# A change to a kernel

A Trainium2 kernel in raw Bass. Each change is traced through the code before it is run; then its result is given, and at the end why.

## The inputs

From the reference program:

~~~python
kernel_name = 'mk_cond_seq_d1_seqx_r4_e78fef'
_drawn_inputs = setup_inputs
def setup_inputs(seed: int=0):
    np.random.seed(seed)
    _w = jnp.asarray
    def _rec_inputs():
        import jax
        import jax.numpy as jnp
        _rk = jax.random.key(seed)
        x = -0.0002928 + 1 * jax.random.normal(jax.random.fold_in(_rk, 1), (32, 64, 256), jnp.float32)
        _lenS = 64 - jax.random.randint(jax.random.fold_in(_rk, 7), (32,), 0, max(1, 64 // 4) + 1, jnp.int32)
        _lenS2 = 64 - jax.random.randint(jax.random.fold_in(_rk, 8), (32,), 0, max(1, 64 // 4) + 1, jnp.int32)
        itok_B_0_7 = jax.random.randint(jax.random.fold_in(_rk, 11), (32,), 0, 8, jnp.int32)
        return (x, itok_B_0_7)
    x, itok_B_0_7 = _rec_inputs()
    def _L0_cond_setup():
        import jax, jax.numpy as jnp
        import numpy as np
        E, H, I = (8, 256, 1024)
        B, S = (4, 256)
        LN_EPS = 1e-12
        key = jax.random.key(seed)
        ks = jax.random.split(key, 8)
        x = jax.random.normal(ks[0], (B, S, H), dtype=jnp.float32)
        expert_idx = jax.random.randint(ks[1], (B,), 0, E, dtype=jnp.int64)
        Wi = jax.random.normal(ks[2], (E, H, I), dtype=jnp.float32) * 0.02
        bi = jnp.zeros((E, I), dtype=jnp.float32)
        Wo = jax.random.normal(ks[3], (E, I, H), dtype=jnp.float32) * 0.02
        bo = jnp.zeros((E, H), dtype=jnp.float32)
        gamma = jnp.ones((E, H), dtype=jnp.float32)
        beta = jnp.zeros((E, H), dtype=jnp.float32)
        return {'input_tensor': x, 'expert_idx': expert_idx, 'Wi': Wi, 'bi': bi, 'Wo': Wo, 'bo': bo, 'gamma': gamma, 'beta': beta}
    _L0_cond_all = _L0_cond_setup()
    _L0_cond_in = {k: v for k, v in _L0_cond_all.items() if k in ('Wi', 'bi', 'Wo', 'bo', 'gamma', 'beta')}
    del _L0_cond_all
    return {'x': x, 'itok_B_0_7': itok_B_0_7, 'L0_cond_Wi': _L0_cond_in['Wi'], 'L0_cond_bi': _L0_cond_in['bi'], 'L0_cond_Wo': _L0_cond_in['Wo'], 'L0_cond_bo': _L0_cond_in['bo'], 'L0_cond_gamma': _L0_cond_in['gamma'], 'L0_cond_beta': _L0_cond_in['beta']}
def setup_inputs(seed=0):
    import zlib
    import numpy as np
    out = dict(_drawn_inputs(seed))
    spreads = {'L0_cond_bi': (0.0, 0.1),
     'L0_cond_bo': (0.0, 0.1),
     'L0_cond_gamma': (1.0, 0.2),
     'L0_cond_beta': (0.0, 0.1)}
    factors = {}
    for name, (base, spread) in spreads.items():
        noise = np.random.default_rng([zlib.crc32(name.encode()), seed]).standard_normal(out[name].shape)
        drawn = base * np.exp(spread * noise) if base else spread * noise
        out[name] = jnp.asarray(drawn.astype(out[name].dtype))
    for name, factor in factors.items():
        out[name] = (out[name] * factor).astype(out[name].dtype)
    return out
~~~

## The kernel

This version passes the check below. Lines that stand in the diff are not repeated here, as marked.

~~~python
from contextlib import ExitStack
import concourse.bass as bass
from concourse import mybir
FP32 = mybir.dt.float32
FP32R = mybir.dt.float32r
I32 = mybir.dt.int32
ALU = mybir.AluOpType
ACT = mybir.ActivationFunctionType
P = 128
LN_EPS = 1e-12
# ... lines 11 to 34 stand in the diff
            return ctx.enter_context(nc.sbuf_tensor(name, shape, dt))
        def pb(name, shape, dt=FP32):
# ... lines 37 to 52 stand in the diff
        gamma_bc = sb("gamma_bc", [P, E, H])
        beta_bc = sb("beta_bc", [P, E, H])
        ident = sb("ident", [P, P])
        r = sb("r", [P, H])
        centred = sb("centred", [P, H])
        stats = sb("stats", [P, 6])
        meanvar = sb("meanvar", [P, 2])
        var_eps = sb("var_eps", [P, 1])
        minus_half = sb("minus_half", [P, 1])
        rstd = sb("rstd", [P, 1])
        scratch = sb("scratch", [P, 1])
# ... lines 64 to 103 stand in the diff
        ranked = sem("ranked")
        permuted = sem("permuted")
        table_ready = sem("table_ready")
# ... lines 107 to 112 stand in the diff
        h_hi_done = sem("h_hi_done")
        h_lo_done = sem("h_lo_done")
        h_used = sem("h_used")
        x_biased = sem("x_biased")
        sums_free = sem("sums_free")
        ln_step = sem("ln_step")
        var_ready = sem("var_ready")
        rstd_ready = sem("rstd_ready")
        y_ready = sem("y_ready")
# ... lines 122 to 128 stand in the diff
            eng.dma_start(wo_in[:, e % 2, :, :], Wo[e, :, :].rearrange("(c p) n -> p c n", p=P)).then_inc(wo_loaded[e % 2], 16)
        def load_rows(eng, dst, src, e0, e1, done):
            eng.dma_start(dst[:, e0:e1, :].rearrange("p e h -> p (e h)"),
                          src[e0:e1, :].rearrange("e h -> (e h)").partition_broadcast(P)).then_inc(done, 16)
# ... lines 133 to 208 stand in the diff
                begin = stop
                if e + 2 < E:
                    load_wi(sp, e + 2)
# ... lines 212 to 226 stand in the diff
            nc.gpsimd.memset(ones[:, :], 1.0).then_inc(const_step, 1)
            nc.gpsimd.memset(ident[:, :], 0.0).then_inc(const_step, 1)
            nc.gpsimd.memset(minus_half[:, :], -0.5).then_inc(const_step, 1)
            pool.wait_ge(const_step, 6)
            nc.gpsimd.affine_select(out=before[:, :], in_=ones[:, :], compare_op=ALU.is_gt, fill=0.0, base=0,
                                    pattern=[[1, B]], channel_multiplier=-1).then_inc(const_step, 1)
# ... lines 233 to 292 stand in the diff
            for e in range(E):
                begin = ends_of[e - 1] if e else 0
# ... lines 295 to 300 stand in the diff
                    act.nop()
                with act.Else():
                    act.nop()
# ... lines 304 to 315 stand in the diff
            def chain(ins):
                steps[0] += 1
                ins.then_inc(sort_step, 1)
                dve.wait_ge(sort_step, steps[0])
            dve.wait_ge(idx_loaded, 16)
# ... lines 321 to 473 stand in the diff
                    with pe.If(last_begin < begin):
                        second_product(n, e - 1)
                    with pe.Else():
                        pe.nop()
            for e in range(E):
# ... lines 479 to 488 stand in the diff
                            second_product_of_last_expert(j, e)
                            pe.nop()
                    pe.nop()
                with pe.Else():
                    second_product_of_last_expert(begin, e)
                    pe.nop()
            last_begin, begin = begin, end
            second_product_of_last_expert(begin, E)
INPUTS = ["x", "itok_B_0_7", "L0_cond_Wi", "L0_cond_bi", "L0_cond_Wo", "L0_cond_bo", "L0_cond_gamma", "L0_cond_beta"]
def kernel(**inputs):
    import numpy as np
    import concourse.bacc as bacc
    from concourse.bass_utils import run_bass_kernel_spmd
    nc = bacc.Bacc("TRN2", target_bir_lowering=False, num_devices=1)
    arrays, args = {}, []
    for name in INPUTS:
        a = np.ascontiguousarray(inputs[name])
        arrays[name + "_dram"] = a
        args.append(nc.dram_tensor(name + "_dram", a.shape, mybir.dt.from_np(a.dtype), kind="ExternalInput").ap())
    y = nc.dram_tensor("y_dram", inputs["x"].shape, FP32, kind="ExternalOutput").ap()
    expert_ffn(nc, *args, y)
    result = run_bass_kernel_spmd(nc, [arrays], core_ids=[0])
    return result.results[0]["y_dram"]
~~~

## The check

Each version is built for the chip and then run in the instruction-level simulator with its race detector on. The run must end, and the outputs must be finite and agree with the reference within bounds. A version can fail by a data race, a semaphore race, a deadlock, NaN or inf, wrong values, a read of memory that it has not written, or a refusal by the build. The simulator fills memory that was never written with NaN and refuses most reads of bytes that still belong to an earlier tile. The race detector takes semaphore waits and drains, with what follows from them, as order. Queue order serves between TensorE's matmuls and transposes, except in the row-tile case below; on another engine it does not order a compute instruction's write after an earlier compute instruction's read, whatever the distance. It also counts as data races, when nothing orders them, two engines on one PSUM bank and 32-partition quadrant, reads included; two matmuls from different row tiles of one tiling mode into one bank and quadrant; and two Pool instructions in which different Q7 cores both read or both write the same 16 partitions, the cores being counted from each operand's start partition. A wait on an engine's compute instruction covers its earlier compute instructions. Most reads of SBUF or PSUM bytes last written under another tensor's name are refused, padding included.

## Change 1, to the kernel above

~~~diff
--- before.py
+++ after.py
@@ -11,24 +11,23 @@
 def expert_ffn(nc, x, idx, Wi, bi, Wo, bo, gamma, beta, out):
     B, S, H = x.shape
     E, _, I = Wi.shape
-    PAIR = P // S
+    TILE = P // S
+    QUAD = 2 * TILE
+    N = QUAD * S
     HC, IC = H // P, I // P
-    MAX_BLOCKS = (B + E) // PAIR
-    TILES = MAX_BLOCKS + 2
-    SLOTS_X = TILES * PAIR
-    PEELED = 4
-    OWN = 2
+    MAX_BLOCKS = (B + (QUAD - 1) * E) // QUAD
+    BLOCKS = MAX_BLOCKS + 1
+    STORE_LAG = 4
+    WARM_UP = 12
     PIECES = 4
-    PER = IC // PIECES
-    STORE_LAG = 6
-    WARM_UP = 12
+    PER = 2 * IC // PIECES
     LN_STEPS = 4
-    assert PAIR == 2
+    assert TILE == 2
     T_BEGIN, T_END, T_WORD = 0, E, 2 * E
     SECOND = B
-    VALID = B * B
-    EXPERT = 2 * VALID
-    T_ALL = T_WORD + TILES
+    THERE = (B * B, 2 * B * B)
+    EXPERT = 4 * B * B
+    T_ALL = T_WORD + 2 * BLOCKS
     ctx = ExitStack()
     with ctx:
         def sb(name, shape, dt=FP32):
@@ -37,16 +36,19 @@
             return ctx.enter_context(nc.psum_tensor(name, shape, dt))
         def sem(name):
             return ctx.enter_context(nc.semaphore(name))
-        wi = sb("wi", [P, E, HC, I])
+        wi_in = sb("wi_in", [P, 2, HC, I])
+        wi_hi = sb("wi_hi", [P, 2, HC, I], FP32R)
+        wi_lo = sb("wi_lo", [P, 2, HC, I], FP32R)
         wo_in = sb("wo_in", [P, 2, IC, H])
         wo_hi = sb("wo_hi", [P, 2, IC, H], FP32R)
         wo_lo = sb("wo_lo", [P, 2, IC, H], FP32R)
-        x_in = sb("x_in", [P, 2 + OWN, H])
-        xs = sb("xs", [P, TILES + 1, H])
-        xT = sb("xT", [P, 2, HC, P])
-        h = sb("h", [P, IC, P])
-        h_hi = sb("h_hi", [P, IC, P], FP32R)
-        h_lo = sb("h_lo", [P, IC, P], FP32R)
+        x_in = sb("x_in", [P, 2, 2, H])
+        xs = sb("xs", [P, BLOCKS + 1, 2, H])
+        xT_hi = sb("xT_hi", [P, HC, N], FP32R)
+        xT_lo = sb("xT_lo", [P, HC, N], FP32R)
+        h = sb("h", [P, IC, N])
+        h_hi = sb("h_hi", [P, IC, N], FP32R)
+        h_lo = sb("h_lo", [P, IC, N], FP32R)
         biT = sb("biT", [P, E * IC])
         bi_rows = sb("bi_rows", [E * IC, P])
         bo_bc = sb("bo_bc", [P, E, H])
@@ -64,40 +66,46 @@
         idx_i = sb("idx_i", [B, 1], I32)
         idx_f = sb("idx_f", [B, 1])
         expert_iota = sb("expert_iota", [B, E])
-        slot_iota = sb("slot_iota", [B, SLOTS_X])
+        slot_iota = sb("slot_iota", [B, 2 * TILE * BLOCKS])
         sample_iota = sb("sample_iota", [B, 1])
         before = sb("before", [B, B])
         ones = sb("ones", [B, B])
         onehot = sb("onehot", [B, E])
-        pairs_i = sb("pairs_i", [B, E], I32)
-        halved_i = sb("halved_i", [B, E], I32)
+        padded_i = sb("padded_i", [B, E], I32)
+        blocks_i = sb("blocks_i", [B, E], I32)
         nblocks = sb("nblocks", [B, E])
         ends = sb("ends", [B, 2 * E])
         place = sb("place", [B, E])
         placed = sb("placed", [B, E])
         slot_of = sb("slot_of", [B, 1])
-        code = sb("code", [B, PAIR])
-        perm = sb("perm", [B, SLOTS_X])
+        code = sb("code", [B, TILE])
+        flagged = sb("flagged", [B, 1])
+        perm = sb("perm", [B, 2 * TILE * BLOCKS])
         table = sb("table", [1, T_ALL], I32)
         preact = pb("preact", [P, IC // 2, 512])
         sums_ps = pb("sums_ps", [P, 2, 512])
         xT_ps = pb("xT_ps", [P, 512])
         tab_ps = pb("tab_ps", [P, 512])
-        def xs_row(n):
-            return xs[:, bass.ds(n, 1), :].rearrange("p o h -> p (o h)")
-        def sums(n):
-            return sums_ps[:, bass.ds(n % 2, 1), 0:H].rearrange("p o h -> p (o h)")
+        def xs_rows(n, tile):
+            return xs[:, bass.ds(n, 1), tile, :].rearrange("p o h -> p (o h)")
+        def sums(tile):
+            return sums_ps[:, tile, 0:H]
         def preact_chunk(c):
-            return preact[:, c // 2, (c % 2) * P:(c % 2 + 1) * P]
+            return preact[:, c // 2, (c % 2) * N:(c % 2 + 1) * N]
+        def piece(part, i):
+            tile, half = i // 2, i % 2
+            return part[:, half * PER:(half + 1) * PER, tile * P:(tile + 1) * P]
         idx_loaded = sem("idx_loaded")
         bi_loaded = sem("bi_loaded")
         bo_loaded = sem("bo_loaded")
         rows_loaded = [sem(f"rows_loaded{e}") for e in range(0, E, 2)]
         wi_loaded = [sem(f"wi_loaded{e}") for e in range(E)]
         wo_loaded = [sem(f"wo_loaded{s}") for s in range(2)]
+        wi_hi_done = sem("wi_hi_done")
+        wi_lo_done = sem("wi_lo_done")
         wo_hi_done = sem("wo_hi_done")
         wo_lo_done = sem("wo_lo_done")
-        first_x_loaded = [sem(f"first_x_loaded{t}") for t in range(OWN)]
+        first_x_loaded = sem("first_x_loaded")
         x_loaded = sem("x_loaded")
         const_step = sem("const_step")
         sort_step = sem("sort_step")
@@ -107,6 +115,7 @@
         biT_ps_ready = sem("biT_ps_ready")
         biT_ready = sem("biT_ready")
         xT_ps_ready = sem("xT_ps_ready")
+        xT_hi_done = sem("xT_hi_done")
         xT_ready = sem("xT_ready")
         preact_ready = sem("preact_ready")
         gelu_done = sem("gelu_done")
@@ -122,7 +131,9 @@
         stored = sem("stored")
         block = ctx.enter_context(nc.Block())
         def load_wi(eng, e):
-            eng.dma_start(wi[:, e, :, :], Wi[e, :, :].rearrange("(k p) n -> p k n", p=P)).then_inc(wi_loaded[e], 16)
+            if e >= 2:
+                eng.wait_ge(wi_lo_done, e - 1)
+            eng.dma_start(wi_in[:, e % 2, :, :], Wi[e, :, :].rearrange("(k p) n -> p k n", p=P)).then_inc(wi_loaded[e], 16)
         def load_wo(eng, e):
             if e >= 2:
                 eng.wait_ge(wo_lo_done, e - 1)
@@ -133,76 +144,70 @@
         def load_gamma_beta(eng, e):
             load_rows(eng, gamma_bc, gamma, e, e + 2, rows_loaded[e // 2])
             load_rows(eng, beta_bc, beta, e, e + 2, rows_loaded[e // 2])
-        def own(t):
-            return isinstance(t, int) and t < OWN
-        def x_buffer(t):
-            return 2 + t if own(t) else t % 2
-        def x_rows(t):
-            if isinstance(t, int):
-                return x_in[:, x_buffer(t), :]
-            return x_in[:, bass.ds(x_buffer(t), 1), :].rearrange("p o h -> p (o h)")
-        def load_block(eng, k, halves=range(PAIR)):
-            t = k + 1
-            w = word(eng, t)
-            if not isinstance(k, int) or k >= OWN:
-                eng.wait_ge(x_loaded, k * (16 * PAIR))
-            if not isinstance(k, int) or k > OWN:
-                eng.wait_ge(x_biased, k)
-                eng.wait_ge(xT_ps_ready, k)
-            for half in halves:
-                eng.dma_start(x_rows(t)[half * S:(half + 1) * S, :],
-                              x[bass.ds(sample(w, half), 1), :, :].rearrange("o s h -> (o s) h")).then_inc(
-                                  first_x_loaded[t] if own(t) else x_loaded, 16)
-        def store_half(eng, n, half, b):
+        def is_first(t):
+            return isinstance(t, int) and t == 0
+        def x_tile(t, tile):
+            return x_in[:, 1 if is_first(t) else 0, tile, :]
+        def load_block(eng, t, tiles=(0, 1)):
+            if not isinstance(t, int):
+                eng.wait_ge(x_biased, t * 2)
+                eng.wait_ge(xT_ps_ready, t)
+            for tile in tiles:
+                w = word(eng, t, tile)
+                for half in range(TILE):
+                    eng.dma_start(x_tile(t, tile)[half * S:(half + 1) * S, :],
+                                  x[bass.ds(sample(w, half), 1), :, :].rearrange("o s h -> (o s) h")).then_inc(
+                                      first_x_loaded if is_first(t) else x_loaded, 16)
+        def store_half(eng, n, tile, half, b):
             eng.dma_start(out[bass.ds(b, 1), :, :].rearrange("o s h -> (o s) h"),
-                          xs_row(n)[half * S:(half + 1) * S, :]).then_inc(stored, 16)
+                          xs_rows(n, tile)[half * S:(half + 1) * S, :]).then_inc(stored, 16)
         def entry(eng, at, hi, lo=0):
             return eng.value_load(table[0:1, bass.ds(at, 1)], min_val=lo, max_val=hi)
         def all_blocks(eng):
-            return entry(eng, T_END + E - 1, MAX_BLOCKS, B // PAIR)
-        def word(eng, t, back=0):
-            return entry(eng, t + (T_WORD - back), E * EXPERT - 1)
+            return entry(eng, T_END + E - 1, MAX_BLOCKS, B // QUAD)
+        def word(eng, t, tile, back=0):
+            return entry(eng, t * 2 + (T_WORD + tile - 2 * back), E * EXPERT - 1)
         def sample(w, half):
             return w // SECOND % B if half else w % B
-        def second_there(w):
-            return w // VALID % 2 > 0
         def expert(eng, w):
             return eng.snap(w // EXPERT)
+        def store_tile(eng, n, tile, w):
+            for half in range(TILE):
+                with eng.If(w // THERE[half] % 2 > 0):
+                    store_half(eng, n, tile, half, sample(w, half))
+                with eng.Else():
+                    eng.nop()
         def store_block(eng, t):
-            w = word(eng, t, STORE_LAG)
-            eng.wait_ge(y_ready, t)
-            store_half(eng, t - (STORE_LAG - 1), 0, sample(w, 0))
-            with eng.If(second_there(w)):
-                store_half(eng, t - (STORE_LAG - 1), 1, sample(w, 1))
-            with eng.Else():
-                eng.nop()
+            words = [word(eng, t, tile, STORE_LAG) for tile in range(2)]
+            eng.wait_ge(y_ready, t * 2)
+            for tile in range(2):
+                store_tile(eng, t - (STORE_LAG - 1), tile, words[tile])
         @block.sync
         def _(sp):
             sp.dma_start(idx_i[:, :], idx.rearrange("(b o) -> b o", o=1)).then_inc(idx_loaded, 16)
             sp.dma_start(bi_rows[:, :], bi.rearrange("e (c p) -> (e c) p", p=P)).then_inc(bi_loaded, 16)
             sp.wait_ge(table_ready, 1)
-            for t in range(OWN + 1):
-                load_block(sp, t - 1, [0])
+            load_block(sp, 0, [0])
+            load_block(sp, 1, [0])
+            load_wi(sp, 1)
             load_rows(sp, bo_bc, bo, 0, E, bo_loaded)
             load_gamma_beta(sp, 0)
-            load_wi(sp, 1)
-            load_block(sp, 3 - 1)
             load_wo(sp, 1)
             blocks = all_blocks(sp)
             begin = 0
             for e in range(E):
                 end = entry(sp, T_END + e, MAX_BLOCKS)
                 stop = sp.snap(end + (end < blocks) + 1).with_bounds(min_val=1, max_val=MAX_BLOCKS + 1)
-                first = PEELED - 1
+                first = 2
                 if e > 0:
-                    first = sp.snap(begin + sum((begin < n) for n in range(1, PEELED)))
+                    first = sp.snap(begin + sum((begin < n) for n in range(1, 3)))
                 with sp.If(first < stop):
-                    with sp.Fori(first, stop) as k:
-                        with sp.If(k > STORE_LAG - 1):
-                            store_block(sp, k.with_bounds(min_val=STORE_LAG, max_val=MAX_BLOCKS))
+                    with sp.Fori(first, stop) as t:
+                        with sp.If(t > STORE_LAG - 1):
+                            store_block(sp, t.with_bounds(min_val=STORE_LAG, max_val=MAX_BLOCKS))
                         with sp.Else():
                             sp.nop()
-                        load_block(sp, k)
+                        load_block(sp, t)
                     sp.nop()
                 with sp.Else():
                     sp.nop()
@@ -212,15 +217,15 @@
                     load_wo(sp, e + 2)
             for more in range(1, STORE_LAG - 1):
                 store_block(sp, blocks + more)
-            w = word(sp, blocks, 1)
-            sp.wait_ge(y_ready, blocks + (STORE_LAG - 1))
-            store_half(sp, blocks, 0, sample(w, 0))
+            w = word(sp, blocks, 0, 1)
+            sp.wait_ge(y_ready, blocks * 2 + (2 * STORE_LAG - 3))
+            store_tile(sp, blocks, 0, w)
             sp.wait_ge(stored, 16 * B)
         @block.gpsimd
         def _(pool):
             nc.gpsimd.iota(expert_iota[:, :], [[1, E]], base=0, channel_multiplier=0,
                            allow_small_or_imprecise_dtypes=True).then_inc(const_step, 1)
-            nc.gpsimd.iota(slot_iota[:, :], [[1, SLOTS_X]], base=0, channel_multiplier=0,
+            nc.gpsimd.iota(slot_iota[:, :], [[1, 2 * TILE * BLOCKS]], base=0, channel_multiplier=0,
                            allow_small_or_imprecise_dtypes=True).then_inc(const_step, 1)
             nc.gpsimd.iota(sample_iota[:, :], [[0, 1]], base=0, channel_multiplier=1,
                            allow_small_or_imprecise_dtypes=True).then_inc(const_step, 1)
@@ -233,60 +238,87 @@
             nc.gpsimd.affine_select(out=ident[:, :], in_=ident[:, :], compare_op=ALU.not_equal, fill=1.0, base=0,
                                     pattern=[[-1, P]], channel_multiplier=1).then_inc(const_step, 1)
             pool.wait_ge(table_ready, 1)
-            def add_bo(t, loads=None):
-                e = expert(pool, word(pool, t))
-                if own(t):
-                    pool.wait_ge(first_x_loaded[t], 16 * PAIR)
+            def split_wo(e):
+                pool.wait_ge(wo_hi_done, e + 1)
+                nc.gpsimd.tensor_tensor(wo_lo[:, e % 2, :, :], wo_in[:, e % 2, :, :],
+                                        wo_hi[:, e % 2, :, :].bitcast(FP32), ALU.subtract).then_inc(wo_lo_done, 1)
+            def add_bo(t):
+                e = expert(pool, word(pool, t, 0))
+                if is_first(t):
+                    pool.wait_ge(first_x_loaded, 16 * QUAD)
                 else:
-                    pool.wait_ge(x_loaded, (loads + (OWN - 1)) * (16 * PAIR))
-                nc.gpsimd.tensor_tensor(xs_row(t + 1), x_rows(t),
-                                        bo_bc[:, bass.ds(e, 1), :].rearrange("p o h -> p (o h)"),
-                                        ALU.add).then_inc(x_biased, 1)
+                    pool.wait_ge(x_loaded, t * (16 * QUAD))
+                for tile in range(2):
+                    nc.gpsimd.tensor_tensor(xs_rows(t + 1, tile), x_tile(t, tile),
+                                            bo_bc[:, bass.ds(e, 1), :].rearrange("p o h -> p (o h)"),
+                                            ALU.add).then_inc(x_biased, 1)
+            def roots(n):
+                for tile in range(2):
+                    pool.wait_ge(var_ready, n * 2 + tile)
+                    nc.gpsimd.tensor_tensor(rstd[:, :], var_eps[:, :], minus_half[:, :],
+                                            ALU.pow).then_inc(rstd_ready, 1)
             blocks = all_blocks(pool)
+            ends_of = [entry(pool, T_END + e, MAX_BLOCKS) for e in range(E)]
+            split_wo(0)
             pool.wait_ge(bo_loaded, 16)
-            for t in range(OWN + 1):
-                add_bo(t, 1)
-            def root(n):
-                pool.wait_ge(var_ready, n)
-                nc.gpsimd.tensor_tensor(rstd[:, :], var_eps[:, :], minus_half[:, :], ALU.pow).then_inc(rstd_ready, 1)
-            with pool.Fori(1, blocks) as n:
-                add_bo(n + 2, n + 1)
-                root(n)
-            root(blocks)
+            add_bo(0)
+            add_bo(1)
+            for e in range(E):
+                begin = ends_of[e - 1] if e else 0
+                if e > 0:
+                    split_wo(e)
+                with pool.If(begin < ends_of[e]):
+                    with pool.Fori(begin, ends_of[e]) as j:
+                        with pool.If(j > 0):
+                            add_bo(j + 1)
+                            roots(j)
+                        with pool.Else():
+                            pool.nop()
+                    pool.nop()
+                with pool.Else():
+                    pool.nop()
+            roots(blocks)
         @block.scalar
         def _(act):
             load_wi(act, 0)
             load_wo(act, 0)
             act.sem_inc(gelu_done, IC)
-            act.sem_inc(h_used, IC)
+            act.sem_inc(h_used, 2 * IC)
+            act.sem_inc(preact_ready, IC)
+            act.sem_inc(var_ready, 1)
+            act.sem_inc(rstd_ready, 1)
             act.sem_inc(h_hi_done, PIECES)
             act.sem_inc(h_lo_done, PIECES)
-            act.sem_inc(y_ready, STORE_LAG - 1)
-            act.sem_inc(x_loaded, OWN * 16 * PAIR - 16 * PAIR)
+            act.sem_inc(y_ready, 2 * STORE_LAG - 2)
             act.wait_ge(const_step, 8)
             nc.scalar.activation(scratch[:, :], minus_half[:, :], ACT.Gelu)
             act.wait_ge(table_ready, 1)
-            for t in range(OWN + 1):
-                load_block(act, t - 1, [1])
+            load_block(act, 0, [1])
+            def split_wi(e):
+                act.wait_ge(wi_loaded[e], 16)
+                if e >= 2:
+                    act.wait_ge(preact_ready, ends_of[e - 2] * IC + IC)
+                nc.scalar.activation(wi_hi[:, e % 2, :, :], wi_in[:, e % 2, :, :], ACT.Copy).then_inc(wi_hi_done, 1)
             def split_wo(e):
                 act.wait_ge(wo_loaded[e % 2], 16 * (e // 2 + 1))
                 if e >= 2:
-                    act.wait_ge(h_used, ends_of[e - 2] * IC + IC)
+                    act.wait_ge(h_used, ends_of[e - 2] * (2 * IC) + 2 * IC)
                 nc.scalar.activation(wo_hi[:, e % 2, :, :], wo_in[:, e % 2, :, :], ACT.Copy).then_inc(wo_hi_done, 1)
             def gelu_block(j):
-                e = expert(act, word(act, j))
+                e = expert(act, word(act, j, 0))
                 for c in range(IC):
                     if c % 2 == 0:
-                        act.wait_ge(preact_ready, j * IC + (c + 2))
+                        act.wait_ge(preact_ready, j * IC + (IC + c + 2))
                     if c % PER == 0:
-                        act.wait_ge(h_lo_done, j * PIECES + (c // PER + 1))
+                        act.wait_ge(h_lo_done, j * PIECES + (PIECES // 2 + c // PER + 1))
                     nc.scalar.activation(h[:, c, :], preact_chunk(c), ACT.Gelu,
                                          bias=biT[:, bass.ds(e * IC + c, 1)]).then_inc(gelu_done, 1)
-                for m in range(PIECES):
-                    act.wait_ge(gelu_done, j * IC + (IC + (m + 1) * PER))
-                    act.wait_ge(h_used, j * IC + (m + 1) * PER)
-                    nc.scalar.activation(h_hi[:, m * PER:(m + 1) * PER, :], h[:, m * PER:(m + 1) * PER, :],
-                                         ACT.Copy).then_inc(h_hi_done, 1)
+                for i in range(PIECES):
+                    act.wait_ge(gelu_done, j * IC + (IC + (i % 2 + 1) * PER))
+                    act.wait_ge(h_used, j * (2 * IC) + (i + 1) * PER)
+                    nc.scalar.activation(piece(h_hi, i), piece(h, i), ACT.Copy).then_inc(h_hi_done, 1)
+            split_wi(0)
+            load_block(act, 1, [1])
             split_wo(0)
             act.wait_ge(biT_ready, 1)
             ends_of = []
@@ -295,6 +327,8 @@
                 ends_of.append(entry(act, T_END + e, MAX_BLOCKS))
                 if e > 0:
                     split_wo(e)
+                if e + 1 < E:
+                    split_wi(e + 1)
                 with act.If(begin < ends_of[e]):
                     with act.Fori(begin, ends_of[e]) as j:
                         gelu_block(j)
@@ -304,12 +338,9 @@
                 if e % 2 == 0 and e + 2 < E:
                     load_gamma_beta(act, e + 2)
             blocks = all_blocks(act)
-            w = word(act, blocks, 1)
-            with act.If(second_there(w)):
-                act.wait_ge(y_ready, blocks + (STORE_LAG - 1))
-                store_half(act, blocks, 1, sample(w, 1))
-            with act.Else():
-                act.nop()
+            w = word(act, blocks, 1, 1)
+            act.wait_ge(y_ready, blocks * 2 + (2 * STORE_LAG - 2))
+            store_tile(act, blocks, 1, w)
         @block.vector
         def _(dve):
             steps = [0]
@@ -321,153 +352,156 @@
             dve.wait_ge(const_step, 8)
             chain(nc.vector.tensor_copy(idx_f[:, :], idx_i[:, :]))
             chain(nc.vector.tensor_scalar(onehot[:, :], expert_iota[:, :], idx_f[:, 0:1], None, ALU.is_equal))
-            chain(nc.vector.scalar_tensor_tensor(code[:, 0:1], idx_f[:, :], float(EXPERT), sample_iota[:, :],
+            chain(nc.vector.tensor_scalar(flagged[:, :], sample_iota[:, :], float(THERE[0]), None, ALU.add))
+            chain(nc.vector.scalar_tensor_tensor(code[:, 0:1], idx_f[:, :], float(EXPERT), flagged[:, :],
                                                  ALU.mult, ALU.add))
-            chain(nc.vector.tensor_scalar(code[:, 1:2], sample_iota[:, :], float(SECOND), float(VALID),
+            chain(nc.vector.tensor_scalar(code[:, 1:2], sample_iota[:, :], float(SECOND), float(THERE[1]),
                                           ALU.mult, ALU.add))
             dve.wait_ge(ranked, 1)
-            chain(nc.vector.tensor_scalar(pairs_i[:, :], tab_ps[0:B, E:2 * E], float(PAIR - 1), None, ALU.add))
-            chain(nc.vector.tensor_scalar(halved_i[:, :], pairs_i[:, :], 1, None, ALU.logical_shift_right))
-            chain(nc.vector.tensor_copy(nblocks[:, :], halved_i[:, :]))
+            chain(nc.vector.tensor_scalar(padded_i[:, :], tab_ps[0:B, E:2 * E], float(QUAD - 1), None, ALU.add))
+            chain(nc.vector.tensor_scalar(blocks_i[:, :], padded_i[:, :], QUAD.bit_length() - 1, None, ALU.logical_shift_right))
+            chain(nc.vector.tensor_copy(nblocks[:, :], blocks_i[:, :]))
             chain(nc.vector.tensor_tensor_scan(ends[:, E:2 * E], ones[:, 0:E], nblocks[:, :], 0.0, ALU.mult, ALU.add))
             chain(nc.vector.tensor_tensor(ends[:, 0:E], ends[:, E:2 * E], nblocks[:, :], ALU.subtract))
-            chain(nc.vector.scalar_tensor_tensor(place[:, :], ends[:, 0:E], float(PAIR), tab_ps[0:B, 0:E],
+            chain(nc.vector.scalar_tensor_tensor(place[:, :], ends[:, 0:E], float(QUAD), tab_ps[0:B, 0:E],
                                                  ALU.mult, ALU.add))
             chain(nc.vector.scalar_tensor_tensor(placed[:, :], place[:, :], 1.0, onehot[:, :],
                                                  ALU.mult, ALU.mult, accum_out=slot_of[:, :]))
             chain(nc.vector.tensor_scalar(perm[:, :], slot_iota[:, :], slot_of[:, 0:1], None, ALU.is_equal))
             chain(nc.vector.tensor_copy(table[0:1, T_BEGIN:T_WORD], ends[0:1, :]))
             dve.wait_ge(permuted, 1)
-            nc.vector.tensor_copy(table[0:1, T_WORD:T_ALL], tab_ps[0:1, 2 * E:2 * E + TILES]).then_inc(table_ready, 1)
+            nc.vector.tensor_copy(table[0:1, T_WORD:T_ALL], tab_ps[0:1, 2 * E:2 * E + 2 * BLOCKS]).then_inc(table_ready, 1)
             dve.wait_ge(table_ready, 1)
             dve.wait_ge(biT_ps_ready, 1)
             nc.vector.tensor_copy(biT[:, :], tab_ps[:, 256:256 + E * IC]).then_inc(biT_ready, 1)
-            def copy_xT(t):
+            def split_xT(t):
                 dve.wait_ge(xT_ps_ready, t + 1)
-                nc.vector.tensor_copy(xT[:, bass.ds(t % 2, 1), :, :].rearrange("p o k n -> p (o k n)"),
-                                      xT_ps[:, 0:H]).then_inc(xT_ready, 1)
-            def layer_norm(n, e):
-                dve.wait_ge(x_biased, n)
-                dve.wait_ge(h_used, n * IC + IC)
-                row = xs_row(n)
-                nc.vector.tensor_tensor(r[:, :], sums(n), row, ALU.add).then_inc(sums_free, 1)
-                dve.wait_ge(sums_free, n + 2)
+                transposed = xT_ps[:, 0:HC * N].rearrange("p (k n) -> p k n", k=HC)
+                nc.vector.tensor_copy(xT_hi[:, :, :], transposed).then_inc(xT_hi_done, 1)
+                dve.wait_ge(xT_hi_done, t + 1)
+                nc.vector.tensor_tensor(xT_lo[:, :, :], transposed, xT_hi[:, :, :].bitcast(FP32),
+                                        ALU.subtract).then_inc(xT_ready, 1)
+            def layer_norm(n, tile, e):
+                q = n * 2 + tile
+                dve.wait_ge(x_biased, n * 2)
+                dve.wait_ge(h_used, q * IC + IC)
+                row = xs_rows(n, tile)
+                nc.vector.tensor_tensor(r[:, :], sums(tile), row, ALU.add).then_inc(sums_free, 1)
+                dve.wait_ge(sums_free, q + 3)
                 nc.vector.bn_stats(stats[:, :], r[:, :]).then_inc(ln_step, 1)
-                dve.wait_ge(ln_step, n * LN_STEPS + 1)
+                dve.wait_ge(ln_step, q * LN_STEPS + 1)
                 dve.sem_inc(ln_step, 1)
                 nc.vector.bn_aggr(meanvar[:, :], stats[:, :]).then_inc(ln_step, 1)
-                dve.wait_ge(ln_step, n * LN_STEPS + 3)
+                dve.wait_ge(ln_step, q * LN_STEPS + 3)
                 nc.vector.tensor_scalar(var_eps[:, :], meanvar[:, 1:2], LN_EPS, None, ALU.add).then_inc(var_ready, 1)
                 nc.vector.scalar_tensor_tensor(centred[:, :], r[:, :], meanvar[:, 0:1],
                                                gamma_bc[:, bass.ds(e, 1), :].rearrange("p o h -> p (o h)"),
                                                ALU.subtract, ALU.mult).then_inc(ln_step, 1)
-                dve.wait_ge(ln_step, n * LN_STEPS + 4)
-                dve.wait_ge(rstd_ready, n)
+                dve.wait_ge(ln_step, q * LN_STEPS + 4)
+                dve.wait_ge(rstd_ready, q)
                 nc.vector.scalar_tensor_tensor(row, centred[:, :], rstd[:, 0:1],
                                                beta_bc[:, bass.ds(e, 1), :].rearrange("p o h -> p (o h)"),
                                                ALU.mult, ALU.add).then_inc(y_ready, 1)
             blocks = all_blocks(dve)
-            very_last_expert = expert(dve, word(dve, blocks, 1))
+            very_last_expert = expert(dve, word(dve, blocks, 0, 1))
             ends_of = [entry(dve, T_END + e, MAX_BLOCKS) for e in range(E // 2)]
-            dve.sem_inc(sums_free, 2)
-            dve.sem_inc(ln_step, LN_STEPS)
-            def split_wo(e):
-                dve.wait_ge(wo_hi_done, e + 1)
-                nc.vector.tensor_tensor(wo_lo[:, e % 2, :, :], wo_in[:, e % 2, :, :],
-                                        wo_hi[:, e % 2, :, :].bitcast(FP32), ALU.subtract).then_inc(wo_lo_done, 1)
-            def split_h(j):
-                for m in range(PIECES):
-                    dve.wait_ge(h_hi_done, j * PIECES + (PIECES + m + 1))
-                    nc.vector.tensor_tensor(h_lo[:, m * PER:(m + 1) * PER, :], h[:, m * PER:(m + 1) * PER, :],
-                                            h_hi[:, m * PER:(m + 1) * PER, :].bitcast(FP32),
+            dve.sem_inc(sums_free, 3)
+            dve.sem_inc(ln_step, 2 * LN_STEPS)
+            def split_wi(e):
+                dve.wait_ge(wi_hi_done, e + 1)
+                nc.vector.tensor_tensor(wi_lo[:, e % 2, :, :], wi_in[:, e % 2, :, :],
+                                        wi_hi[:, e % 2, :, :].bitcast(FP32), ALU.subtract).then_inc(wi_lo_done, 1)
+            def split_h(j, pieces):
+                for i in pieces:
+                    dve.wait_ge(h_hi_done, j * PIECES + (PIECES + i + 1))
+                    nc.vector.tensor_tensor(piece(h_lo, i), piece(h, i), piece(h_hi, i).bitcast(FP32),
                                             ALU.subtract).then_inc(h_lo_done, 1)
-            for t in range(OWN):
-                copy_xT(t)
-            split_wo(0)
+            split_wi(0)
+            split_xT(0)
             ends_of += [entry(dve, T_END + e, MAX_BLOCKS) for e in range(E // 2, E)]
             for e in range(E):
                 begin, end = ends_of[e - 1] if e else 0, ends_of[e]
-                if e > 0:
-                    split_wo(e)
+                if e + 1 < E:
+                    split_wi(e + 1)
                 if e % 2 == 0:
                     dve.wait_ge(rows_loaded[e // 2], 16 * 2)
                 with dve.If(begin < end):
                     with dve.Fori(begin, end) as j:
-                        last_expert = expert(dve, word(dve, j, 1))
-                        copy_xT(j + 2)
-                        split_h(j)
+                        last_expert = expert(dve, word(dve, j, 0, 1))
+                        split_xT(j + 1)
+                        split_h(j, (0, 1))
                         with dve.If(j > 0):
-                            layer_norm(j, last_expert)
+                            layer_norm(j, 0, last_expert)
+                        with dve.Else():
+                            dve.nop()
+                        split_h(j, (2, 3))
+                        with dve.If(j > 0):
+                            layer_norm(j, 1, last_expert)
                         with dve.Else():
                             dve.nop()
                     dve.nop()
                 with dve.Else():
                     dve.nop()
-            layer_norm(blocks, very_last_expert)
+            for tile in range(2):
+                layer_norm(blocks, tile, very_last_expert)
         @block.tensor
         def _(pe):
             pe.wait_ge(const_step, 8)
             pe.wait_ge(sort_step, 2)
             nc.tensor.matmul(tab_ps[0:B, 0:E], before[:, :], onehot[:, :], start=True, stop=True)
             nc.tensor.matmul(tab_ps[0:B, E:2 * E], ones[:, :], onehot[:, :], start=True, stop=True).then_inc(ranked, 1)
-            pe.wait_ge(sort_step, 12)
-            for half in range(PAIR):
-                last = nc.tensor.matmul(tab_ps[0:1, 2 * E:2 * E + TILES], code[:, half:half + 1],
-                                        perm[:, :].rearrange("b (t s) -> b s t", s=PAIR)[:, half, :],
-                                        start=(half == 0), stop=(half == PAIR - 1))
+            pe.wait_ge(sort_step, 13)
+            for half in range(TILE):
+                last = nc.tensor.matmul(tab_ps[0:1, 2 * E:2 * E + 2 * BLOCKS], code[:, half:half + 1],
+                                        perm[:, :].rearrange("b (t s) -> b s t", s=TILE)[:, half, :],
+                                        start=(half == 0), stop=(half == TILE - 1))
             last.then_inc(permuted, 1)
             pe.wait_ge(bi_loaded, 16)
             pe.wait_ge(table_ready, 1)
             nc.tensor.transpose(tab_ps[:, 256:256 + E * IC], bi_rows[:, :],
                                 ident[0:E * IC, 0:E * IC]).then_inc(biT_ps_ready, 1)
             for _ in range(WARM_UP):
-                nc.tensor.matmul(preact_chunk(0), ident[:, :], ident[:, :], start=True, stop=True)
-            def transpose_from(buffer):
+                nc.tensor.matmul(preact[:, 0, 0:P], ident[:, :], ident[:, :], start=True, stop=True)
+            def transpose_x(t):
+                if is_first(t):
+                    pe.wait_ge(first_x_loaded, 16 * QUAD)
+                else:
+                    pe.wait_ge(x_loaded, t * (16 * QUAD))
+                    pe.wait_ge(xT_ready, t)
                 for k in range(HC):
-                    last = nc.tensor.transpose(xT_ps[:, k * P:(k + 1) * P],
-                                               x_in[:, buffer, k * P:(k + 1) * P], ident[:, :])
+                    for tile in range(2):
+                        at = k * N + tile * P
+                        last = nc.tensor.transpose(xT_ps[:, at:at + P], x_tile(t, tile)[:, k * P:(k + 1) * P],
+                                                   ident[:, :])
                 last.then_inc(xT_ps_ready, 1)
-            def transpose_x(t, loads=None):
-                if own(t):
-                    pe.wait_ge(first_x_loaded[t], 16 * PAIR)
-                else:
-                    pe.wait_ge(x_loaded, (loads + (OWN - 1)) * (16 * PAIR))
-                if not isinstance(t, int) or t > 0:
-                    pe.wait_ge(xT_ready, t)
-                if own(t):
-                    transpose_from(x_buffer(t))
-                else:
-                    with pe.If(t % 2 > 0):
-                        transpose_from(1)
-                    with pe.Else():
-                        transpose_from(0)
             def first_product(j, e):
                 pe.wait_ge(xT_ready, j + 1)
                 for c in range(IC):
                     if c % 2 == 0:
                         pe.wait_ge(gelu_done, j * IC + (c + 2))
                     for k in range(HC):
-                        last = nc.tensor.matmul(preact_chunk(c), wi[:, e, k, c * P:(c + 1) * P],
-                                                xT[:, bass.ds(j % 2, 1), k, :].rearrange("p o n -> p (o n)"),
-                                                start=(k == 0), stop=(k == HC - 1))
+                        for w, xT in ((wi_hi, xT_hi), (wi_hi, xT_lo), (wi_lo, xT_hi)):
+                            last = nc.tensor.matmul(preact_chunk(c), w[:, e % 2, k, c * P:(c + 1) * P], xT[:, k, :],
+                                                    start=(k == 0 and w is wi_hi and xT is xT_hi),
+                                                    stop=(k == HC - 1 and w is wi_lo))
                     last.then_inc(preact_ready, 1)
             def second_product(n, e):
-                into = sums(n)
-                pe.wait_ge(sums_free, n)
                 pe.wait_ge(wo_lo_done, e + 1)
-                for m in range(PIECES):
-                    chunks = range(m * PER, (m + 1) * PER)
-                    pe.wait_ge(h_hi_done, n * PIECES + (m + 1))
+                for i in range(PIECES):
+                    tile, half = i // 2, i % 2
+                    chunks = range(half * PER, (half + 1) * PER)
+                    if half == 0:
+                        pe.wait_ge(sums_free, n * 2 + tile)
+                    pe.wait_ge(h_hi_done, n * PIECES + (i + 1))
                     for c in chunks:
                         for w in (wo_hi, wo_lo):
-                            nc.tensor.matmul(into, h_hi[:, c, :], w[:, e % 2, c, :],
+                            nc.tensor.matmul(sums(tile), h_hi[:, c, tile * P:(tile + 1) * P], w[:, e % 2, c, :],
                                              start=(c == 0 and w is wo_hi), stop=False)
-                    pe.wait_ge(h_lo_done, n * PIECES + (m + 1))
+                    pe.wait_ge(h_lo_done, n * PIECES + (i + 1))
                     for c in chunks:
-                        nc.tensor.matmul(into, h_lo[:, c, :], wo_hi[:, e % 2, c, :],
+                        nc.tensor.matmul(sums(tile), h_lo[:, c, tile * P:(tile + 1) * P], wo_hi[:, e % 2, c, :],
                                          start=False, stop=(c == IC - 1)).then_inc(h_used, 1)
             transpose_x(0)
-            transpose_x(1)
             last_begin, begin, end = 0, 0, entry(pe, T_END, MAX_BLOCKS)
             def second_product_of_last_expert(n, e):
                 if e > 0:
@@ -479,10 +513,10 @@
                 if e > 0:
                     last_begin, begin, end = begin, end, entry(pe, T_END + e, MAX_BLOCKS)
                 with pe.If(begin < end):
-                    pe.wait_ge(wi_loaded[e], 16)
+                    pe.wait_ge(wi_lo_done, e + 1)
                     with pe.Fori(begin, end) as j:
                         first_product(j, e)
-                        transpose_x(j + 2, j + 1)
+                        transpose_x(j + 1)
                         with pe.If(j > begin):
                             second_product(j, e)
                         with pe.Else():
~~~

### Trace

1. Hunks in order.
 - Constants: 4-sample blocks, `N=256`, `MAX_BLOCKS=(32+24)//4=14`, `BLOCKS=15`, `PER=4`, `STORE_LAG=4`, `T_ALL=16+30=46`.
 - Buffers: `wi_in/hi/lo`, `x_in`, `xs`, `xT_hi/lo`, wider `h`, `h_hi`, `h_lo`.
 - Table helpers, `sums(tile)`, `piece`; new semaphores `wi_hi_done`, `wi_lo_done`, `xT_hi_done`.
 - SP: loads, stores and their waits.
 - Pool: `split_wo` moves here, `add_bo` and `roots` per tile.
 - ACT: new starting increments, `split_wi`, pieces of `h_hi`.
 - DVE: sort steps, `split_xT`, `layer_norm` per tile, `split_wi`, `split_h`.
 - PE: `perm` wait 13, `transpose_x`, three-term `first_product`, `second_product` per tile.

2. Space. Per partition: `wi` trio 49152, `wo` trio 49152, `x_in` 4096, `xs` 32768, `xT` pair 4096, `h` trio 24576, bias/gamma/beta 24576, the rest about 4 KB. That is near 192500 bytes, against the roughly 208 KiB that the Trainium skill page on SBUF calls usable. PSUM is 4+2+1+1 = 8 banks. Both fit.

3. Table. Is every word decodable? `code[:,0]` is idx*4096+sample+1024 and `code[:,1]` is sample*32+2048; the sum has separate fields and stays below 32768. DVE chain steps: idx_f 1, onehot 2, flagged 3, code 4 and 5, padded 6, blocks 7, nblocks 8, scan 9, subtract 10, place 11, placed 12, perm 13. PE's `sort_step` wait of 13 covers `perm`. The last word index is 16+2*14+1=45, inside 46. This closes.

4. x loads. Is buffer 0 overwritten early? Block 0 uses buffer 1, the others buffer 0. Loading t≥2 waits `x_biased >= 2t` and `xT_ps_ready >= t`, so both readers of t-1 are done. Each block brings 4*16=64, and the waits are t*64 for t=1,2,... On SP, expert 0 with end=1 gives stop 3, loading t=2; the last stop is blocks+1, so t=blocks is loaded, as `transpose_x(j + 1)` needs at j=blocks-1. Closed.

5. Stores. `y_ready` starts at 6. Block b is finished at 2b+8; `store_block` at t=b+4 waits 2t=2b+8 and reads xs row t-3=b+1. The tail waits 2*blocks+5 and 2*blocks+6, for tiles 0 and 1 of the last block. The counts agree.

6. `xT`. DVE overwrites `xT_hi` for t after `xT_ps_ready >= t+1`; PE issues that transpose after `first_product(t-1)`, and a wait covers earlier instructions of its engine. PE rewrites `xT_ps` after `xT_ready >= t`, which follows both DVE reads. No race here.

7. `wi`. ACT rewrites slot e%2 after `preact_ready >= ends_of[e-2]*8+8`, with 8 given at the start; `wi_lo` follows through `wi_hi_done`, and the load waits `wi_lo_done >= e-1`. PE waits `wi_lo_done >= e+1`. Bank c//2 of `preact` holds chunks c and c+1; gelu waits for both, and PE waits for both gelus. `start` for chunk c+1 clears bits of chunk c only after c's group is complete. Closed.

8. `h` pieces. gelu of block j waits `h_lo_done` 4j+3 at c=0 and 4j+4 at c=4. With 4 at the start, block j-1 piece i brings 4j+i+1, so pieces 2 and 3, the second tile's halves, are covered. `h_hi` piece i waits `h_used >= 16j+4(i+1)`; block j-1 brings 16+16(j-1)+4(i+1), the same number. These are right.

9. `layer_norm` counters, first call. It comes at j=1, so n=1, tile 0, q=2. `h_used` must reach 2*8+8=24: 16 at the start plus 8 from block 0 tile 0, met. `ln_step` starts at 8 and first asks 9, met by `bn_stats`. `var_ready` starts at 1 and Pool asks 2, met; `rstd_ready` starts at 1 and DVE asks 2, met.

10. The same call's `sums_free`. Does its starting count fit? `dve.sem_inc(sums_free, 3)` starts it at 3. The only other increment is `nc.vector.tensor_tensor(r[:, :], sums(tile), row, ALU.add).then_inc(sums_free, 1)`. At q=2 this makes 4. The next line is `dve.wait_ge(sums_free, q + 3)`, which asks 5. In general the value after call q is 3+(q-1)=q+2, one short of the wait.

11. Could another increment supply the missing one? ACT's list of starting increments names `gelu_done`, `h_used`, `preact_ready`, `var_ready`, `rstd_ready`, `h_hi_done`, `h_lo_done`, `y_ready`, not `sums_free`. PE only waits on it: n=1 asks 2 and 3, met; n=2 tile 0 asks 4, met after the first call; n=2 tile 1 asks 5. The next increment is in the following `layer_norm` call on DVE itself, behind the blocked wait. The version before had start 2, n=1, wait `n + 2` = 3 after one increment, which agreed; here the start and the wait do not agree.

12. Is the call reached on every input? `blocks` is at least 32//4=8, so j=1 always occurs and DVE enters `layer_norm(j, 0, last_expert)`. Before it, DVE needs `split_xT(2)` and `split_h(1, (0, 1))`. PE transposes block 2 after `first_product(1)`; SP loads block 2 after `x_biased >= 4`, given by `add_bo(0)` and `add_bo(1)`. ACT's `h_hi` pieces 0 and 1 of block 1 need `h_used` 20 and 24, from block 0 tile 0, whose `h_lo` pieces are split at j=0. All of these can run. If an expert boundary lies between blocks 0 and 1, `split_wo` and `split_wi` on the way have their loads issued ahead, so it is still reached.

13. Consequences. DVE stops with `sums_free` at 4. Pool stays at `var_ready >= 2`, which `var_eps` never raises; `h_lo` pieces 2 and 3 of block 1 are never written; `y_ready` stays at 6 and SP's stores never begin.

14. Weighing. Memory accesses traced up to that point are ordered, and new operands are legal as far as printed: Pool reads only SBUF, and DVE takes one PSUM input at a time. The Trainium skill does not say how Pool rounds into float32r, but that would matter only to values. The missing count is certain on every schedule and comes before any output, so the forecast is a hang at the first `dve.wait_ge(sums_free, q + 3)`.

Verdict before the run: it deadlocks (chance of passing: 3 in 100).

### Result

The version deadlocked.

~~~text
DeadlockException: Deadlock detected!
simulate(): machine quiescent with 7 timeline(s) still parked — deadlock:
  Core 0: DVE waits for an instruction of its own.
  The program has branches, so an instruction said to be still to come may never run.
  Core 0: DVE is stuck at I-4896 (BNStats, kernel.py:391): sums_free (Sem139) is 4 and must be >= 5. DVE I-4886 (TensorTensor, kernel.py:389) adds 1 on each pass of its loop, and DVE is stuck in that loop at I-4896; 15 more instructions would add to it.
  Core 0: PL is stuck at I-2696 (TensorTensor, kernel.py:258): var_ready (Sem141) is 1 and must be >= 2. DVE I-4907 (TensorScalarPtr, kernel.py:396) would add 1, but comes 5 instructions after I-4896, where DVE is stuck; 15 more instructions would add to it.
  Core 0: PE is stuck at I-6766 (RegisterAlu, just before kernel.py:498): sums_free (Sem139) is 4 and must be >= 5. DVE I-4886 (TensorTensor, kernel.py:389) adds 1 on each pass of its loop, and DVE is stuck in that loop at I-4896; 15 more instructions would add to it.
  Core 0: SP is stuck at I-8693 (FusedRegOps, just after kernel.py:165): y_ready (Sem143) is 6 and must be >= 8. DVE I-4921 (TensorScalarPtr, kernel.py:402) would add 1, but comes 11 instructions after I-4896, where DVE is stuck; 15 more instructions would add to it.
  Core 0: ACT is stuck at I-8969 (FusedRegOps, just before kernel.py:314): h_lo_done (Sem136) is 10 and must be >= 11. DVE I-4873 (TensorTensor, kernel.py:417) adds 1 on each pass of its loop, and DVE is stuck in that loop at I-4896; 27 more instructions would add to it.
~~~

## Trying a fix

Steps 10 and 11 found this fault: `sums_free` is 4 and DVE's wait `q + 3` asks 5 at q=2, on the BNStats line. The repair must ask `q + 2` and keep the start of 3: PE's `n * 2 + tile` then still needs the previous read of that tile's bank, which a start of 4 would leave uncovered.

~~~diff
--- before.py
+++ after.py
@@ -388,5 +388,5 @@
                 row = xs_rows(n, tile)
                 nc.vector.tensor_tensor(r[:, :], sums(tile), row, ALU.add).then_inc(sums_free, 1)
-                dve.wait_ge(sums_free, q + 3)
+                dve.wait_ge(sums_free, q + 2)
                 nc.vector.bn_stats(stats[:, :], r[:, :]).then_inc(ln_step, 1)
                 dve.wait_ge(ln_step, q * LN_STEPS + 1)
~~~

After call q the count is 3+(q-1), so the wait covers exactly the sum just issued and `bn_stats` reads a finished `r`. PE's wait equals the count after call q-2, the last reader of the same bank. `ln_step`, `var_ready`, `rstd_ready` and the store counts also agree, and no space changes. What remains is a fault that the early stop hid, such as an order at an expert boundary or the values of the split weights; none shows in the printed lines. Chance of passing: 88 in 100.

The patched version passed the check.

The pass confirms that the wait for `q + 2` can be met and still holds `bn_stats` until `r` is written; it cures the fault and adds no order beyond that. Nothing of the change is given up. The checked run ended with agreeing values, but it tested the hunks together, so none is proven alone, and the patched version was not run on a chip. The word "must" above is too strict: a start of 4 with the wait `q + 3` would also fit if PE's wait on `sums_free` were raised by one (not run).

## Why change 1 failed

The rule is semaphore arithmetic, taken from the code: a wait passes only if the start plus the increments that can happen before it reach the number asked. The Trainium skill's VectorE page adds why the wait has to stay: consecutive Vector instructions do not make a read-after-write safe. In the earlier kernel a start of 2 and the wait `n + 2` agreed. A chip would hang as well, because the code contains no increment that could release the wait (not run).

The trace in hindsight. The forecast of a hang was right. Step 10 decided it, step 11 excluded any other increment, and step 12 showed that the call is reached. The result bears out step 13; `h_lo_done` at 10 is the start of 4, four pieces of block 0 and two of block 1. Step 12 argued an expert boundary between blocks 0 and 1 only briefly, and the failing run settles only that DVE reached the call. The patched version then passed, so no second fault that the check can see lay behind this one.

To carry over. When a change renumbers a loop counter that feeds semaphore waits, such as n becoming q = n * 2 + tile, recompute for each semaphore the starting increment plus the increments made before the first wait, and compare that sum with the wait's value at the first index; then compare the increments per step of the index with the growth of the wait's value.
